# A change to a kernel

A Trainium2 kernel in raw Bass. Each change is traced through the code before it is run; then its result is given, and at the end why.

## The inputs

From the reference program:

~~~python
kernel_name = 'mk_xattn_ffn_d2_seqx_r8_0dfbd4'
~~~

The reference program's inputs, by name, type and shape:

~~~text
x: float32 [4, 256, 256]
ctx_2048: float32 [4, 256, 256]
L0_ffn_router_w: float32 [32, 256]
L0_ffn_router_b: float32 [32]
L0_ffn_gate_w: float32 [32, 192, 256]
L0_ffn_up_w: float32 [32, 192, 256]
L0_ffn_down_w: float32 [32, 256, 192]
L0_ffn_shared_gate_w: float32 [192, 256]
L0_ffn_shared_up_w: float32 [192, 256]
L0_ffn_shared_down_w: float32 [256, 192]
L1_xattn_gamma: float32 []
L1_ffn_gate_w: float32 [8, 256]
L1_ffn_w1: float32 [8, 176, 256]
L1_ffn_w2: float32 [8, 176, 256]
L1_ffn_w3: float32 [8, 256, 176]
L1_ffn_sw1: float32 [352, 256]
L1_ffn_sw2: float32 [352, 256]
L1_ffn_sw3: float32 [256, 352]
~~~

## The kernel

This version passes the check below. Parts that the changes do not touch are left out, as marked.

~~~python
from contextlib import ExitStack
import numpy as np
import concourse.bass as bass
from concourse import mybir
ALU = mybir.AluOpType
ACT = mybir.ActivationFunctionType
AX = mybir.AxisListType
F32 = mybir.dt.float32
F16 = mybir.dt.float16
BF16 = mybir.dt.bfloat16
I32 = mybir.dt.int32
U32 = mybir.dt.uint32
P = 128
BLOCK = 64
# ... lines 15 to 21 left out
HEAD = 32
class Moe:
    def __init__(self, name, E, K, half, shared, n_tok):
        self.name, self.E, self.K, self.J, self.S = name, E, K, half, shared
        most = (n_tok * K + BLOCK * E - 1) // BLOCK
        self.tiles = -(-most // 2)
# ... lines 28 to 30 left out
def mk_xattn_ffn(nc, x, ctx, ctxT, router_w0, router_b0, w_gu0, w_dn0, gamma, router_w1, w_gu1, w_dn1, out):
    NT, _, H = x.shape
    C = H // P
    n_tok = NT * P
    NB = ctx.shape[0]
    HPT = P // HEAD
    nheads = NT * HPT
    SCALE = float(HEAD) ** -0.5
    L0 = Moe("m0", router_w0.shape[2], 4, w_dn0.shape[0], 1, n_tok)
# ... lines 40 to 45 stand in the diff
        def sem(name):
            return es.enter_context(nc.semaphore(name))
        bank = [es.enter_context(nc.psum_tensor(f"bank{i}", [P, 512], F32)) for i in range(8)]
        W_COLS = (L0.S + L0.E) * L0.stride
        arena = sb("arena", [P, W_COLS])
        x_sb = sb("x_sb", [P, NT, H])
# ... lines 52 to 59 stand in the diff
        iota_e = sb("iota_e", [P, L0.E])
        thr = sb("thr", [P, n_tok // BLOCK])
        tokid = sb("tokid", [P, NT])
        gamma_sb = sb("gamma_sb", [P, 1])
        rw0 = sb("rw0", [P, C, L0.E])
        rb0 = sb("rb0", [P, L0.E])
# ... lines 66 to 88 left out
        def routed(name, shape_of, dt=F32, rows=P):
            flat = sb(name, [rows, max(int(np.prod(shape_of(L))) for L in (L0, L1))], dt)
            for L in (L0, L1):
                shape = shape_of(L)
                v = flat[:, 0:int(np.prod(shape))]
                small[L.name][name] = v.rearrange("p (t k) -> p t k", t=shape[0]) if len(shape) == 2 else v
        routed("lg", lambda L: (NT, L.E))
        routed("m16", lambda L: (NT, L.E), BF16)
        for n in ("top", "idxf"):
            routed(n, lambda L: (NT, 8))
        routed("idx", lambda L: (NT, 8), U32)
        for n, dt in (("rw", F32), ("slotf", F32), ("tf", F32), ("pf", F32), ("sloti", I32), ("ti", I32), ("pi", I32),
                      ("back", U32)):
            routed(n, lambda L: (NT, L.K), dt)
        for n in ("s1", "s2"):
            routed(n, lambda L: (NT,))
# ... lines 105 to 111 stand in the diff
        routed("te", lambda L: (L.blocks,), rows=1)
        routed("etab", lambda L: (L.blocks,), I32, rows=1)
        nm = sb("att_nm", [P, 4, 2])
        def part(at, cols):
            return arena[:, at:at + cols], at + cols
        LATE = 4
        late0 = (W_COLS // L0.stride - LATE) * L0.stride
        at = late0
        v_c, at = part(at, NB * C * H)
        c_c, at = part(at, NB * C * H)
        wq, at = part(at, NB * C * H // 2)
# ... lines 123 to 132 left out
        for L, at in ((L0, late0), (L1, L1_SCRATCH_AT)):
# ... lines 134 to 140 left out
            at = max(at, at0)
# ... lines 142 to 152 left out
        at = 0
        _, at = part(at, (L1.S + L1.E) * L1.stride)
        vT, at = part(at, NB * C * H)
        vT = vT.rearrange("p (b k n) -> p b k n", b=NB, k=C)
        k_sb, at = part(at, NT * H)
        k_sb = k_sb.rearrange("p (t n) -> p t n", t=NT)
        pr_sb, at = part(at, 4 * 2 * H)
# ... lines 160 to 166 stand in the diff
        assert at1 <= (L0.S + 3 * EARLY) * L0.stride
        back_rows = {}
        at = BACK_AT
        for L in (L0, L1):
            r, _ = part(at, NT * L.K * H)
            back_rows[L.name] = r.rearrange("p (t k h) -> p t k h", t=NT, k=L.K)
# ... lines 173 to 175 left out
        batch_in = [sem(f"batch_in{b}") for b in range(NB)]
        ctxT_in = sem("ctxT_in")
        kv_in = [sem(f"kv_in{b}") for b in range(NB)]
        q_ready = sem("q_ready")
        small_in = sem("small_in")
        w_shared, w_early, w_late, w1_in = sem("w_shared"), sem("w_early"), sem("w_late"), sem("w1_in")
        consts = sem("consts")
        dve_step = sem("dve_step")
        pool_step = sem("pool_step")
# ... lines 185 to 196 stand in the diff
            m = {n: sem(f"{L.name}_{n}") for n in (
                "xn_ready xn_stored rt_T rt_Tsb logits exp_in exp_out onehots t_done xT_copied gu_second dn_second g_done "
                "sg_ready h_ready ht_done hT_copied d_done y_copied ").split()}
            m["xg_in"] = [sem(f"{L.name}_xg_in{i}") for i in range(BUFS)]
            m["y_stored"] = [sem(f"{L.name}_y_stored{i}") for i in range(BUFS)]
            m["early"] = {n: sem(f"{L.name}_early_{n}") for n in
                          "g_done evacuated h_ready ht_done hT_copied d_done y_copied added".split()}
            m["after"] = {n: sem(f"{L.name}_after_{n}") for n in
                          "g_done evacuated h_ready ht_done hT_copied d_done added".split()}
            m.update(routed_once, nth=1 if L is L0 else 2)
            if L is L0:
                m["rows_in"] = [sem(f"{L.name}_rows_in{i}") for i in range(3)]
# ... lines 209 to 225 stand in the diff
        def inverse_deviation(engine, link, tiles, scale):
            a, b = tiles[0], tiles[-1] + 1
            h, r, w = ve[:, a:b], rstd[:, a:b], nt[:, a:b]
            link(engine.tensor_scalar(h, mv[:, a:b, 1], LN_EPS, -0.5 / scale ** 2, ALU.add, ALU.mult))
            link(engine.tensor_scalar(r.bitcast(I32), h.bitcast(I32), -0.5, float(0x5F3759DF - 2 ** 30 - 2 ** 22),
                                      ALU.mult, ALU.add))
            for _ in range(3):
                link(engine.tensor_tensor(w, h, r, ALU.mult))
                link(engine.tensor_tensor(w, w, r, ALU.mult))
                if engine is nc.vector:
                    link(engine.scalar_tensor_tensor(out=r, in0=w, scalar=1.5, in1=r, op0=ALU.add, op1=ALU.mult))
# ... lines 237 to 243 stand in the diff
                sp.dma_start(x_sb[:, t:t + 2, :], x[t:t + 2].rearrange("t p h -> p t h")).then_inc(batch_in[t // 2], 16)
            n0 = L0.S + L0.E
            def experts(L, a, b, w_gu, w_dn, done):
                w = arena[:, a * L.stride:b * L.stride].rearrange("p (e c) -> p e c", c=L.stride)
                sp.dma_start(w[:, :, 0:L.gu], w_gu[:, a:b, :]).then_inc(done, 16)
# ... lines 249 to 255 stand in the diff
                sp.wait_ge(m["t_done"], s - BUFS + 1)
                sp.dma_start(xg[:, s % BUFS, :], xn_d[L.name][t * P:(t + 1) * P, :]).then_inc(m["rows_in"][s % BUFS], 16)
            def store_tiles(L):
                m = M[L.name]
                for s in range(L.tiles):
                    sp.wait_ge(m["y_copied"], s + 1)
                    sp.dma_start(ys_d[L.name][s * P:(s + 1) * P, :], ysb[:, s % BUFS, :]).then_inc(m["y_stored"][s % BUFS], 16)
                    if L.tiles - BUFS < s + 1 <= L.tiles - BUFS + len(last_work[L.name]):
                        shared_rows(L, s + BUFS)
                    if L is L0 and kv_free <= s + 1 < kv_free + 2 * NB:
                        b, second_half = divmod(s + 1 - kv_free, 2)
                        if second_half:
                            sp.dma_start(vT[:, b], ctxT[b].rearrange("(k p) n -> p k n", p=P)).then_inc(kv_in[b], 16)
# ... lines 269 to 271 left out
                for b in range(BUFS):
                    sp.wait_ge(m["y_stored"][b], 16 * (L.tiles // BUFS))
            sp.wait_ge(ctxT_in, 16)
            experts(L0, 0, L0.S, w_gu0, w_dn0, w_shared)
            for i, a in enumerate(range(L0.S, n0 - LATE, EARLY)):
                if i == 2:
                    sp.wait_ge(xq_ready, 2)
# ... lines 279 to 281 left out
            sp.wait_ge(M["m0"]["t_done"], 1)
            experts(L0, n0 - LATE, n0 - last, w_gu0, w_dn0, w_late)
            sp.wait_ge(M["m0"]["early"]["g_done"], n_early["m0"])
            sp.wait_ge(M["m0"]["after"]["g_done"], n_mid["m0"])
            experts(L0, n0 - last, n0, w_gu0, w_dn0, w_late)
            store_tiles(L0)
            sp.wait_ge(M["m0"]["d_done"], L0.tiles + len(last_work["m0"]))
            for k in range(2):
                sp.wait_ge(*returned(L0, NT - 1, L0.K - 2 + k))
# ... lines 291 to 295 left out
            for t in range(NT):
                sp.wait_ge(out_ready, t + 1)
                sp.dma_start(out[t], x_sb[:, t, :]).then_inc(stored, 16)
            sp.wait_ge(stored, 16 * NT)
        @block.gpsimd
        def _(pool):
            step = [0]
            def link(ins):
                step[0] += 1
                ins.then_inc(pool_step, 1)
                pool.wait_ge(pool_step, step[0])
# ... lines 307 to 329 left out
            pool.wait_ge(stats_ready, 1)
            inverse_deviation(nc.gpsimd, link, range(h), 1.0)
            link(nc.gpsimd.tensor_tensor(nmr[:, 0:h], mv[:, 0:h, 0], rstd[:, 0:h], ALU.mult))
            nc.gpsimd.tensor_scalar(nmr[:, 0:h], nmr[:, 0:h], -1.0, None, ALU.mult).then_inc(ln_ready, 1)
            def early_shared(L):
                q, work = M[L.name]["early"], early_work[L.name]
                for n in range(len(work) + 1):
                    if n < len(work):
                        pool.wait_ge(q["evacuated"], n + 1)
                        if n >= 2:
                            pool.wait_ge(q["ht_done"], n - 1)
                        nc.gpsimd.tensor_tensor(hh[:, n % 2, 0:2 * L.J], sg[:, n % 2, 0:2 * L.J], up[:, n % 2, 0:2 * L.J],
                                                ALU.mult).then_inc(q["h_ready"], 1)
                    if n >= 1:
                        t = work[n - 1][1]
                        pool.wait_ge(q["y_copied"], n)
                        nc.gpsimd.tensor_tensor(x_sb[:, t, :], x_sb[:, t, :], ysb[:, (n - 1) % 2, :],
                                                ALU.add).then_inc(q["added"], 1)
            def gathers(L):
# ... lines 349 to 351 left out
                for s in range(L.tiles):
                    b = s % BUFS
                    if s >= BUFS:
                        pool.wait_ge(m["t_done"], s - BUFS + 1)
# ... lines 356 to 384 stand in the diff
            gather_back(L1)
        @block.scalar
        def _(act):
# ... lines 388 to 390 left out
            act.dma_start(rb0[:], router_b0.to_broadcast([P, L0.E])).then_inc(small_in, 16)
            act.dma_start(rw1[:], router_w1).then_inc(small_in, 16)
            act.dma_start(gamma_sb[:], gamma.to_broadcast([P, 1])).then_inc(small_in, 16)
            def normalise(t, done):
                nc.scalar.activation(xn[:, t, :], x_sb[:, t, :], ACT.Identity, bias=nmr[:, t:t + 1],
                                     scale=rstd[:, t:t + 1]).then_inc(done, 1)
# ... lines 397 to 415 left out
            def early_shared(L, start=0, end=None):
                q, J2, N = M[L.name]["early"], 2 * L.J, len(early_work[L.name])
                for n in range(start, N + 1 if end is None else end):
                    if n >= 1:
                        hT_out(L, q, n - 1)
                    if n < N:
                        act.wait_ge(q["g_done"], n + 1)
                        if n >= 2:
                            act.wait_ge(q["h_ready"], n - 1)
                        nc.scalar.activation(sg[:, n % 2, 0:J2], bank[4 + n % 2][:, 0:J2], ACT.Silu)
                        nc.scalar.activation(up[:, n % 2, 0:J2], bank[4 + n % 2][:, J2:2 * J2],
                                             ACT.Copy).then_inc(q["evacuated"], 1)
                    if L is L0 and n == 0:
                        act.wait_ge(M["m0"]["exp_in"], 1)
                        nc.scalar.activation(small["m0"]["rw"][:], small["m0"]["rw"][:],
                                             ACT.Exp).then_inc(M["m0"]["exp_out"], 1)
                    if n >= 1:
                        act.wait_ge(q["d_done"], n)
                        if n >= 3:
                            act.wait_ge(q["added"], n - 2)
                        nc.scalar.activation(ysb[:, (n - 1) % 2, :], bank[7][:, 0:H], ACT.Copy).then_inc(q["y_copied"], 1)
# ... lines 437 to 447 left out
            def tiles(L):
                m, d = M[L.name], small[L.name]
                top = (L.S + L.E - 1) * L.stride
# ... lines 451 to 484 left out
            early_shared(L0)
            after_shared(L0, 0, n_mid["m0"])
            act.wait_ge(w_early, 32 * -(-(L0.E - LATE) // EARLY))
            tiles(L0)
            def softmax_exp(g):
# ... lines 490 to 516 stand in the diff
            act.wait_ge(M["m1"]["exp_in"], 2)
            for n in ("rw", "lg"):
                nc.scalar.activation(small["m1"][n][:], small["m1"][n][:], ACT.Exp).then_inc(M["m1"]["exp_out"], 1)
            after_shared(L1, n_mid["m1"], len(after_work["m1"]))
        @block.vector
        def _(dve):
            step = [0]
            def link(ins):
                step[0] += 1
                ins.then_inc(dve_step, 1)
                dve.wait_ge(dve_step, step[0])
            V = nc.vector
            def statistics(tiles, arrived=None):
                for t in tiles:
                    if arrived is not None and t % 2 == 0:
                        dve.wait_ge(arrived[t // 2], 16)
                    ins = V.bn_stats(st[:, t, :], x_sb[:, t, :])
                link(ins)
                for t in tiles:
                    ins = V.bn_aggr(mv[:, t, :], st[:, t, :])
                return ins
            def normalise(tiles, done=None):
                for t in tiles:
                    ins = V.tensor_scalar(xn[:, t, :], x_sb[:, t, :], mv[:, t, 0:1], rstd[:, t:t + 1],
                                          ALU.subtract, ALU.mult)
                    if done is not None:
                        ins.then_inc(done, 1)
                return ins
            def layernorm(tiles, done=None):
                link(statistics(tiles))
                inverse_deviation(V, link, tiles, 1.0)
                return normalise(tiles, done)
# ... lines 549 to 554 left out
            V.tensor_reduce(amc[:], ctx16, AX.X, ALU.max, apply_absolute_value=True).then_inc(amc_ready, 1)
# ... lines 556 to 559 left out
            V.tensor_scalar(diag[0:16, :], ident[0:16, 0:16], col16[0:16, :], None, ALU.mult).then_inc(diag_ready, 1)
            def negated_means(a, b, done):
                V.scalar_tensor_tensor(out=nmr[:, a:b], in0=mv[:, a:b, 0], scalar=-1.0, in1=rstd[:, a:b],
                                       op0=ALU.mult, op1=ALU.mult).then_inc(done, 1)
# ... lines 564 to 590 left out
            for t in range(NT):
# ... lines 592 to 600 left out
                if t == NT // 2:
                    dve.wait_ge(x1_ready, NT // 2)
                    statistics(range(NT // 2)).then_inc(stats_ready, 1)
            dve.wait_ge(x1_ready, NT)
# ... lines 605 to 629 stand in the diff
                    V.tensor_tensor(d["lg"][:], d["lg"][:], d["top"][:, :, 0:1].broadcast_to([P, NT, E]),
                                    ALU.subtract).then_inc(m["exp_in"], 1)
                dve.wait_ge(m["counts"], m["nth"])
# ... lines 633 to 639 stand in the diff
                                ALU.is_ge).then_inc(m["cmp"], 1)
                link(V.tensor_scalar(d["startb"][:], bank[3][:, 16:16 + E], float(BLOCK), None, ALU.mult))
                link(V.tensor_tensor(r["base"], bank[2][:, 0:NT * E].rearrange("p (t e) -> p t e", t=NT),
                                     d["startb"][:].unsqueeze(1).broadcast_to([P, NT, E]), ALU.add))
                link(V.tensor_tensor(r["pr"], r["oh"], r["base"].unsqueeze(2).broadcast_to([P, NT, K, E]), ALU.mult))
                link(V.tensor_reduce(d["slotf"][:], r["pr"], AX.X, ALU.add))
# ... lines 646 to 654 left out
                for t in range(NT):
                    w = r["til1"][:, t * K:(t + 1) * K, :]
                    V.tensor_scalar(w, w, tokid[:, t:t + 1], None, ALU.mult)
                    for k in range(K):
                        V.tensor_scalar(r["pos1"][:, t * K + k, :], iota16[:], d["pf"][:, t, k:k + 1], None,
                                        ALU.is_equal).then_inc(m["onehots"], 1)
                dve.wait_ge(m["owner"], m["nth"])
                link(V.tensor_scalar(d["te"][:], bank[1][0:1, 0:L.blocks], float(E - 1), None, ALU.min))
                V.tensor_scalar(d["etab"][:], d["te"][:], float(L.S), float(L.stride), ALU.add,
                                ALU.mult).then_inc(m["table_e"], 1)
                dve.wait_ge(m["tokens"], m["nth"])
                V.tensor_copy(d["tab"][:], bank[0][:, 0:L.tiles]).then_inc(m["table"], 1)
            def after_shared(L, a, b, last=False):
                q, J2, work = M[L.name]["after"], 2 * L.J, after_work[L.name]
                for n in range(a, b + 1):
                    if n < b:
# ... lines 671 to 673 left out
                        V.tensor_tensor(hh[:, n % 2, 0:J2], sg[:, n % 2, 0:J2], bank[4 + n % 2][:, J2:2 * J2],
                                        ALU.mult).then_inc(q["h_ready"], 1)
                    if n > a:
                        t = work[n - 1][1]
                        dve.wait_ge(q["d_done"], n)
                        V.tensor_tensor(x_sb[:, t, :], x_sb[:, t, :], bank[7][:, 0:H], ALU.add).then_inc(q["added"], 1)
# ... lines 680 to 682 left out
            def tiles(L, between=None):
                m, d = M[L.name], small[L.name]
                J2 = 2 * L.J
                top = (L.S + L.E - 1) * L.stride
# ... lines 687 to 699 left out
                def y_copy(s):
                    dve.wait_ge(m["d_done"], s + 1)
                    if s >= L.tiles:
                        t = last_work[L.name][s - L.tiles][1]
                        V.tensor_tensor(x_sb[:, t, :], x_sb[:, t, :], bank[6 + s % 2][:, 0:H],
                                        ALU.add).then_inc(m["y_copied"], 1)
# ... lines 706 to 712 left out
                dve.wait_ge(m["early"]["added"], n_early[L.name])
                every_tile = L.tiles + len(last_work[L.name])
                for s in range(every_tile):
# ... lines 716 to 720 left out
                    V.tensor_tensor(hh[:, s % 2, 0:J2], sg[:, s % 2, 0:J2], bank[2 + s % 2][:, J2:2 * J2],
                                    ALU.mult).then_inc(m["h_ready"], 1)
# ... lines 723 to 730 left out
            def combine(L, t, ready):
                m, d, rows = M[L.name], small[L.name], back_rows[L.name]
# ... lines 733 to 746 left out
            def routed_shares():
                d = small["m0"]
                dve.wait_ge(M["m0"]["exp_out"], 1)
# ... lines 750 to 753 left out
            end = L0.tiles + len(last_work["m0"])
            dve.wait_ge(small_in, 64)
            dve.wait_ge(M["m0"]["early"]["added"], n_early["m0"])
            dve.wait_ge(M["m0"]["after"]["added"], n_mid["m0"])
            tiles(L0, {1: routed_shares})
            def head_max(g):
                dve.wait_ge(s_done, g + 1)
                if g >= 4:
# ... lines 762 to 784 stand in the diff
            head_max(0)
            head_max(1)
# ... lines 787 to 815 stand in the diff
            tiles(L1)
            dve.wait_ge(M["m1"]["early"]["added"], n_early["m1"])
            d = small["m1"]
            dve.wait_ge(M["m1"]["exp_out"], 2)
            link(V.tensor_reduce(d["s2"][:], d["lg"][:], AX.X, ALU.add))
            link(V.reciprocal(d["s2"][:], d["s2"][:]))
# ... lines 822 to 824 left out
        def _(pe):
            T = nc.tensor
            pe.wait_ge(consts, 8)
            pe.wait_ge(amc_ready, 1)
            T.transpose(bank[2][0:16, 0:P], amc[:], ident[:]).then_inc(amcT_done, 1)
            pe.wait_ge(diag_ready, 1)
            T.matmul(bank[3][:, 0:16], ones32[0:16, :], diag[0:16, :], start=True, stop=True).then_inc(amb_done, 1)
# ... lines 832 to 846 left out
            def shared_steps(L, part, a, b, start, end):
                q = M[L.name][part]
                work = (early_work if part == "early" else after_work)[L.name]
                J2 = 2 * L.J
                for n in range(start, end):
                    if n > a:
                        pe.wait_ge(q["h_ready"], n)
                        if n >= 2:
                            pe.wait_ge(q["hT_copied"], n - 1)
                        for h in range(2):
                            ins = T.transpose(bank[6][0:L.J, h * P:(h + 1) * P], hh[:, (n - 1) % 2, h * L.J:(h + 1) * L.J],
                                              ident[:])
                        ins.then_inc(q["ht_done"], 1)
                    if n < b:
                        i, t = work[n]
                        if n >= 2:
                            pe.wait_ge(q["evacuated"], n - 1)
                            pe.wait_ge(q["h_ready"], n - 1)
                        for c in range(C):
                            at = i * L.stride + c * 2 * J2
                            ins = T.matmul(bank[4 + n % 2][:, 0:2 * J2], RS[L.name]["xT"][:, t, c, :],
                                           arena[:, at:at + 2 * J2], start=(c == 0), stop=(c == C - 1))
                        ins.then_inc(q["g_done"], 1)
                    if n > a:
                        pe.wait_ge(q["hT_copied"], n)
                        if n >= 2:
                            pe.wait_ge(q["y_copied" if part == "early" else "added"], n - 1)
                        elif part == "after":
                            pe.wait_ge(M[L.name]["early"]["y_copied"], n_early[L.name])
                        for h in range(2):
                            at = work[n - 1][0] * L.stride + L.gu + h * H
                            ins = T.matmul(bank[7][:, 0:H], hT[0:L.J, (n - 1) % 2, h, :], arena[0:L.J, at:at + H],
                                           start=(h == 0), stop=(h == 1))
# ... lines 880 to 886 stand in the diff
                    for c in range(C):
                        at = ((t % 2) * C + c) * P
                        ins = T.transpose(bank[i % 2][:, at:at + P], xn[:, t, c * P:(c + 1) * P], ident[:])
                ins.then_inc(m["rt_T"], 1)
            def routing(L, rw, w_in, turned=0):
                m, d, r = M[L.name], small[L.name], RS[L.name]
                E, K = L.E, L.K
                for i in range(turned, 2):
                    turn_rows(L, i)
                for i in range(NT // 2):
                    if L is L0 and i == 2:
                        turn_rows(L, 2)
                        turn_rows(L, 3)
                    elif L is L1 and i == 1:
# ... lines 901 to 919 stand in the diff
                ins.then_inc(m["counts"], 1)
                T.matmul(bank[2][:, 0:NT * E], tri16[:], d["m16"][:].rearrange("p t e -> p (t e)"), start=True, stop=False,
                         skip_group_check=True)
                for t in range(NT - 1):
                    n = NT - 1 - t
                    T.matmul(bank[2][:, (t + 1) * E:NT * E], ones16[:],
# ... lines 926 to 943 stand in the diff
                top = (L.S + L.E - 1) * L.stride
                gu2, dn2 = second[L.name]
                pe.wait_ge(m["table_e"], m["nth"])
# ... lines 947 to 960 left out
                def gate_up(s, c, off):
                    if s >= L.tiles:
                        at = off + c * 2 * J2
# ... lines 964 to 966 left out
                    T.matmul(bank[2 + s % 2][0:BLOCK, 0:2 * J2], xT[:, s % 2, c, 0:BLOCK],
                             arena[:, bass.ds(off + c * 2 * J2, 2 * J2)], start=(c == 0), stop=(c == C - 1),
                             tile_position=(0, 0))
# ... lines 970 to 979 left out
                def down(s, off):
# ... lines 981 to 985 left out
                    for a in range(2):
                        if s >= L.tiles:
                            at = off + L.gu + a * H
# ... lines 989 to 991 left out
                        T.matmul(bank[6 + s % 2][0:BLOCK, 0:H], hT[0:L.J, s % 2, a, 0:BLOCK],
                                 arena[0:L.J, bass.ds(off + L.gu + a * H, H)], start=(a == 0), stop=(a == 1),
                                 tile_position=(0, 0))
# ... lines 995 to 1000 left out
                for s in range(every_tile):
# ... lines 1002 to 1014 left out
                    after = weights_of(s + 1) if s + 1 < every_tile else None
# ... lines 1016 to 1024 left out
            def scores(p):
                t = p // 2
                pe.wait_ge(kv_in[t // 2], 32)
                pe.wait_ge(q_ready, t + 1)
                if p >= 2:
                    pe.wait_ge(p_raw, 4 * (p - 1))
                for q in range(2):
                    for g in (2 * p, 2 * p + 1):
                        rows = slice(g % HPT * HEAD, (g % HPT + 1) * HEAD)
# ... lines 1034 to 1037 left out
            def turn_p(g):
                pe.wait_ge(p_raw, 2 * g + 2)
                if g >= 2:
                    pe.wait_ge(pT_ready, g - 1)
                for k in range(2):
                    for q in range(2):
                        ins = T.transpose(bank[4 + g % 2][:, (2 * k + q) * P:(2 * k + q + 1) * P],
# ... lines 1045 to 1064 stand in the diff
            for p in range(nheads // 2):
                turn_p(2 * p)
                turn_p(2 * p + 1)
# ... lines 1068 to 1071 left out
            pe.wait_ge(p_raw, 2 * (nheads - 2))
# ... lines 1073 to 1077 left out
            shared_steps(L1, "after", n_mid["m1"], len(after_work["m1"]), n_mid["m1"], len(after_work["m1"]) + 1)
def kernel(**inputs):
# ... lines 1080 to 1100 left out
    H = x.shape[2]
# ... lines 1102 to 1114 left out
~~~

## The check

Each version is built for the chip and then run in the instruction-level simulator with its race detector on. The run must end, and the outputs must be finite and agree with the reference within bounds. A version can fail by a data race, a semaphore race, a deadlock, NaN or inf, wrong values, a read of memory that it has not written, or a refusal by the build. The simulator fills memory that was never written with NaN and refuses most reads of bytes that still belong to an earlier tile.

## Change 1, to the kernel above

~~~diff
--- before.py
+++ after.py
@@ -40,6 +40,7 @@
     L1 = Moe("m1", router_w1.shape[2], 2, w_dn1.shape[0], 2, n_tok)
     for L in (L0, L1):
         L.stride = L.gu + 2 * H
+    L0.known, L1.known = NT // 2, NT - 2
     with ExitStack() as es:
         def sb(name, shape, dt=F32):
             return es.enter_context(nc.sbuf_tensor(name, shape, dt))
@@ -52,8 +53,8 @@
         xn = sb("xn", [P, NT, H])
         ident = sb("ident", [P, P])
         ident16 = sb("ident16", [P, P], BF16)
-        tri16 = sb("tri16", [P, P], BF16)
-        tri_in16 = sb("tri_in16", [P, P], BF16)
+        tri2 = sb("tri2", [P, 2, P], BF16)
+        tri16, tri_in16 = tri2[:, 0, :], tri2[:, 1, :]
         ones16 = sb("ones16", [P, P], BF16)
         ones32 = sb("ones32", [P, P])
         iota16 = sb("iota16", [P, P], F16)
@@ -105,7 +106,7 @@
         routed("junk", lambda L: (n_tok // BLOCK,))
         for n in ("cnt", "ntc", "endc"):
             routed(n, lambda L: (1,))
-        routed("ntr", lambda L: (P,), BF16)
+        routed("ntr", lambda L: (2, L.E), BF16)
         routed("cmp", lambda L: (L.blocks,), BF16)
         routed("startb", lambda L: (L.E,))
         routed("tab", lambda L: (L.tiles,), U32)
@@ -160,7 +161,9 @@
         pT_sb, at = part(at, 2 * HPT * 2 * H)
         pr_sb = pr_sb.rearrange("p (b q k) -> p b q k", b=4, q=2)
         pT_sb = pT_sb.rearrange("p (b k q) -> p b k q", b=2 * HPT, k=2)
-        inv_sb, at = part(at, H)
+        sum_sb, at = part(at, 2 * 2 * HPT)
+        inv_sb, at = part(at, 2 * 2 * HPT)
+        sum_sb, inv_sb = (s.rearrange("p (b q h) -> p b q h", b=2, q=2) for s in (sum_sb, inv_sb))
         att_sb, at = part(at, H)
         assert at <= L1_SCRATCH_AT
         c_x, at1 = part((L0.S + 2 * EARLY) * L0.stride, NT * H)
@@ -185,12 +188,10 @@
         amc_ready, amcT_done, diag_ready, amb_done = (sem(n) for n in ("amc_ready", "amcT_done", "diag_ready", "amb_done"))
         c_mag, wq_ready, xq_ready, xqT_done, xqT_sb, xp_done, x1_ready = (
             sem(n) for n in ("c_mag", "wq_ready", "xq_ready", "xqT_done", "xqT_sb", "xp_done", "x1_ready"))
-        rows_back = [sem(f"rows_back{i}") for i in range(3)]
-        under_way = {"m0": 2, "m1": 3}
+        rows_back = [sem(f"rows_back{i}") for i in range(2)]
         def returned(L, t, k):
-            j, n = t * L.K + k, under_way[L.name]
-            earlier = NT * L0.K // 2 if L is L1 and j % n < 2 else 0
-            return rows_back[j % n], 16 * (earlier + j // n + 1)
+            j = t * L.K + k + (NT * L0.K if L is L1 else 0)
+            return rows_back[j % 2], 16 * (j // 2 + 1)
         routed_once = {n: sem(f"routing_{n}") for n in "mask counts ntiles starts cmp owner tokens table_e table".split()}
         M = {}
         for L in (L0, L1):
@@ -209,17 +210,18 @@
             M[L.name] = m
         x2_ready, s_done, nm_ready, p_raw, tp_done, pT_ready, av_done, x3_ready = (
             sem(n) for n in ("x2_ready", "s_done", "nm_ready", "p_raw", "tp_done", "pT_ready", "av_done", "x3_ready"))
-        inv_ready, att_ready = sem("inv_ready"), sem("att_ready")
+        inv_ready, att_raw, att_ready = sem("inv_ready"), sem("att_raw"), sem("att_ready")
         stats_ready, rstd_ready = sem("stats_ready"), sem("rstd_ready")
         ln_ready, ln1_done = sem("ln_ready"), sem("ln1_done")
+        chain_ready, last_ready = sem("chain_ready"), sem("last_ready")
         out_ready, stored = sem("out_ready"), sem("stored")
         block = es.enter_context(nc.Block())
         late_tile = (L0.E - LATE) // 2
         kv_free = -(-(L0.full + -(-((L1.S + L1.E) * L1.stride + 2 * NT * H) // L0.stride) - L0.S) // 2)
         assert kv_free + 2 * NB <= L0.tiles
         every = {L.name: [(i, t) for i in range(L.S) for t in range(NT)] for L in (L0, L1)}
-        n_early = {"m0": 4, "m1": 4}
-        n_mid = {"m0": 1, "m1": 3}
+        n_early = {"m0": 4, "m1": 1}
+        n_mid = {"m0": 1, "m1": 1}
         early_work = {n: every[n][:n_early[n]] for n in every}
         last_work = {"m0": every["m0"][n_early["m0"] + n_mid["m0"]:], "m1": []}
         after_work = {n: every[n][n_early[n]:len(every[n]) - len(last_work[n])] for n in every}
@@ -237,7 +239,8 @@
                 else:
                     link(engine.tensor_scalar(w, w, 1.5, None, ALU.add))
                     link(engine.tensor_tensor(r, w, r, ALU.mult))
-        by_pool = {5: ((4, 5), SCALE), 12: ((0, 1), 1.0), 14: ((6, 7), SCALE), 20: ((2, 3), 1.0), 28: ((4, 5), 1.0)}
+        by_pair = {4: (2, 3), 12: (4, 5), 19: (6, 7)}
+        by_pool = {22: (0, 1), 24: (2, 3), 28: (4, 5)}
         @block.sync
         def _(sp):
             for t in range(0, NT, 2):
@@ -249,7 +252,11 @@
                 sp.dma_start(w[0:L.J, :, L.gu:L.stride], w_dn[:, a:b, :]).then_inc(done, 16)
             def store_xn(L):
                 m = M[L.name]
-                sp.wait_ge(m["xn_ready"], NT)
+                if L is L1:
+                    sp.wait_ge(m["xn_ready"], NT - 2)
+                    sp.wait_ge(last_ready, 2)
+                else:
+                    sp.wait_ge(m["xn_ready"], NT)
                 sp.dma_start(xn_d[L.name].rearrange("(t p) h -> p t h", p=P), xn[:]).then_inc(m["xn_stored"], 16)
             def shared_rows(L, s):
                 m, t = M[L.name], last_work[L.name][s - L.tiles][1]
@@ -356,29 +363,27 @@
                     nc.gpsimd.indirect_dma_start(
                         out=xg[:, b, :], out_offset=None, in_=xn_d[L.name],
                         in_offset=bass.IndirectOffsetOnAxis(ap=d["tab"][:, s:s + 1], axis=0)).then_inc(m["xg_in"][b], 16)
-            def gather_back(L, after=None):
+            def gather_back(L):
                 m, d = M[L.name], small[L.name]
                 for b in range(BUFS):
                     pool.wait_ge(m["y_stored"][b], 16 * (L.tiles // BUFS))
                 for t in range(NT):
                     for k in range(L.K):
                         landed, count = returned(L, t, k)
-                        if t * L.K + k >= under_way[L.name]:
+                        if t * L.K + k >= 2:
                             pool.wait_ge(landed, count - 16)
                         nc.gpsimd.indirect_dma_start(
                             out=back_rows[L.name][:, t, k, :], out_offset=None, in_=ys_d[L.name],
                             in_offset=bass.IndirectOffsetOnAxis(ap=d["back"][:, t, k:k + 1], axis=0)
                         ).then_inc(landed, 16)
-                    if after is not None and t == after[0]:
-                        after[1]()
             def deviations(i):
                 pool.wait_ge(stats_ready, i + 2)
-                inverse_deviation(nc.gpsimd, link, *by_pool[sorted(by_pool)[i]])
+                inverse_deviation(nc.gpsimd, link, by_pool[sorted(by_pool)[i]], 1.0)
                 pool.sem_inc(rstd_ready, 1)
             early_shared(L0)
             gathers(L0)
-            gather_back(L0, (5, lambda: deviations(0)))
-            for i in range(1, len(by_pool)):
+            gather_back(L0)
+            for i in range(len(by_pool)):
                 deviations(i)
             early_shared(L1)
             gathers(L1)
@@ -490,27 +495,40 @@
                 act.wait_ge(nm_ready, g + 1)
                 if g >= 4:
                     act.wait_ge(tp_done, g - 3)
+                t, h = divmod(g, HPT)
+                if t >= 2:
+                    act.wait_ge(inv_ready, t - 1)
                 for q in range(2):
                     nc.scalar.activation(pr_sb[:, g % 4, q, :], bank[g % 4][:, q * H:(q + 1) * H], ACT.Exp,
-                                         bias=nm[:, g % 4, q:q + 1]).then_inc(p_raw, 1)
+                                         bias=nm[:, g % 4, q:q + 1],
+                                         accum_out=sum_sb[:, t % 2, q, h:h + 1]).then_inc(p_raw, 1)
             def pT_copy(g):
                 act.wait_ge(tp_done, g + 1)
                 if g >= 2 * HPT:
                     act.wait_ge(av_done, g // HPT - 1)
                 nc.scalar.activation(pT_sb[:, g % (2 * HPT)].rearrange("p k q -> p (k q)"), bank[4 + g % 2][:],
                                      ACT.Copy).then_inc(pT_ready, 1)
-            for g in range(3):
-                softmax_exp(g)
+            def queries(n, tiles):
+                act.wait_ge(chain_ready, n)
+                for t in tiles:
+                    normalise(t, q_ready)
+            queries(1, [0])
+            softmax_exp(0)
+            softmax_exp(1)
+            queries(2, [1])
+            softmax_exp(2)
             for g in range(nheads):
                 pT_copy(g)
                 if g == nheads - 1:
                     router_copies(L1, [0])
                 if g + 3 < nheads:
                     softmax_exp(g + 3)
+                if g in by_pair:
+                    queries(3 + sorted(by_pair).index(g), by_pair[g])
             router_copies(L1, (1, 2))
-            early_shared(L1, 0, 2)
+            early_shared(L1, 0, 1)
             router_copies(L1, [3])
-            early_shared(L1, 2)
+            early_shared(L1, 1)
             after_shared(L1, 0, n_mid["m1"])
             act.wait_ge(w1_in, 96)
             tiles(L1)
@@ -605,25 +623,29 @@
             def routing(L):
                 m, d, r = M[L.name], small[L.name], RS[L.name]
                 E, K = L.E, L.K
-                dve.wait_ge(m["logits"], NT)
-                lg = bank[2][:, 0:NT * E].rearrange("p (t e) -> p t e", t=NT)
                 if L is L0:
                     dve.wait_ge(small_in, 64)
-                    link(V.tensor_tensor(d["lg"][:], lg, rb0[:].unsqueeze(1).broadcast_to([P, NT, E]), ALU.add))
-                else:
-                    link(V.tensor_copy(d["lg"][:], lg))
-                for t in range(NT):
-                    ins = V.max(d["top"][:, t, :], d["lg"][:, t, :])
-                link(ins)
-                for t in range(NT):
-                    ins = V.max_index(d["idx"][:, t, :], d["top"][:, t, :], d["lg"][:, t, :])
-                link(ins)
-                link(V.tensor_copy(d["idxf"][:], d["idx"][:]))
-                link(V.tensor_tensor(r["oh"], iota_e[:, 0:E].unsqueeze(1).unsqueeze(1).broadcast_to([P, NT, K, E]),
-                                     d["idxf"][:, :, 0:K].unsqueeze(3).broadcast_to([P, NT, K, E]), ALU.is_equal))
-                with nc.allow_low_precision(reason="sums of at most one 1"):
-                    V.tensor_reduce(d["m16"][:], r["oh"].rearrange("p t k e -> p t e k"), AX.X,
-                                    ALU.add).then_inc(m["mask"], 1)
+                cut = L.known
+                for a, b, held in ((0, cut, bank[2]), (cut, NT, bank[3])):
+                    n, lg = b - a, held[:, 0:NT * E].rearrange("p (t e) -> p t e", t=NT)
+                    dve.wait_ge(m["logits"], b)
+                    if L is L0:
+                        link(V.tensor_tensor(d["lg"][:, a:b, :], lg[:, a:b, :],
+                                             rb0[:].unsqueeze(1).broadcast_to([P, n, E]), ALU.add))
+                    else:
+                        link(V.tensor_copy(d["lg"][:, a:b, :], lg[:, a:b, :]))
+                    for t in range(a, b):
+                        ins = V.max(d["top"][:, t, :], d["lg"][:, t, :])
+                    link(ins)
+                    for t in range(a, b):
+                        ins = V.max_index(d["idx"][:, t, :], d["top"][:, t, :], d["lg"][:, t, :])
+                    link(ins)
+                    link(V.tensor_copy(d["idxf"][:, a:b, :], d["idx"][:, a:b, :]))
+                    link(V.tensor_tensor(r["oh"][:, a:b], iota_e[:, 0:E].unsqueeze(1).unsqueeze(1).broadcast_to([P, n, K, E]),
+                                         d["idxf"][:, a:b, 0:K].unsqueeze(3).broadcast_to([P, n, K, E]), ALU.is_equal))
+                    with nc.allow_low_precision(reason="sums of at most one 1"):
+                        ins = V.tensor_reduce(d["m16"][:, a:b, :], r["oh"][:, a:b].rearrange("p t k e -> p t e k"), AX.X, ALU.add)
+                ins.then_inc(m["mask"], 1)
                 V.tensor_tensor(d["rw"][:], d["top"][:, :, 0:K], d["top"][:, :, 0:1].broadcast_to([P, NT, K]),
                                 ALU.subtract).then_inc(m["exp_in"], 1)
                 if L is L1:
@@ -633,7 +655,7 @@
                 link(V.tensor_copy(d["cnt"][0:E, :], bank[3][0:E, 0:1]))
                 link(V.tensor_scalar(d["junk"][0:E, :], thr[0:E, :], d["cnt"][0:E, :], None, ALU.is_lt, ALU.add,
                                      accum_out=d["ntc"][0:E, :]))
-                V.tensor_scalar(d["ntr"][0:E, :], ones16[0:E, :], d["ntc"][0:E, :], None, ALU.mult).then_inc(m["ntiles"], 1)
+                V.tensor_scalar(d["ntr"][0:E, :, :], tri2[0:E, :, 0:E], d["ntc"][0:E, :], None, ALU.mult).then_inc(m["ntiles"], 1)
                 dve.wait_ge(m["starts"], m["nth"])
                 link(V.tensor_copy(d["endc"][0:E, :], bank[3][0:E, 8:9]))
                 V.tensor_scalar(d["cmp"][0:E, :], iota16[0:E, 0:L.blocks], d["endc"][0:E, :], None,
@@ -762,23 +784,26 @@
                     dve.wait_ge(p_raw, 2 * g - 6)
                 V.tensor_reduce(nm[:, g % 4, :], bank[g % 4][:].rearrange("p (q k) -> p q k", q=2),
                                 AX.X, ALU.max, negate=True).then_inc(nm_ready, 1)
+            def head_inverses(t):
+                dve.wait_ge(p_raw, 2 * HPT * (t + 1))
+                if t >= 2:
+                    dve.wait_ge(av_done, t - 1)
+                V.reciprocal(inv_sb[:, t % 2], sum_sb[:, t % 2]).then_inc(inv_ready, 1)
             def tile_out(t):
                 dve.wait_ge(av_done, t + 1)
-                V.reciprocal(inv_sb, bank[6 + t % 2][:, H:2 * H]).then_inc(inv_ready, 1)
-                dve.wait_ge(inv_ready, t + 1)
-                V.scalar_tensor_tensor(out=att_sb, in0=bank[6 + t % 2][:, 0:H], scalar=gamma_sb[:], in1=inv_sb,
-                                       op0=ALU.mult, op1=ALU.mult).then_inc(att_ready, 1)
+                V.tensor_scalar(att_sb, bank[6 + t % 2][:, 0:H], gamma_sb[:], None, ALU.mult).then_inc(att_raw, 1)
+                dve.wait_ge(att_raw, t + 1)
+                V.tensor_tensor(att_sb, att_sb, bank[6 + t % 2][:, H:2 * H], ALU.mult).then_inc(att_ready, 1)
                 dve.wait_ge(att_ready, t + 1)
                 V.tensor_tensor(x_sb[:, t, :], x_sb[:, t, :], att_sb, ALU.add).then_inc(x3_ready, 1)
             def take(t):
                 combine(L0, t, x2_ready)
                 dve.wait_ge(x2_ready, t + 1)
             dve.wait_ge(M["m0"]["y_copied"], end)
-            def queries(tiles, deviations=False):
-                if not deviations:
-                    link(statistics(tiles))
-                    inverse_deviation(V, link, tiles, SCALE)
-                normalise(tiles, q_ready)
+            def queries(tiles):
+                link(statistics(tiles))
+                inverse_deviation(V, link, tiles, SCALE)
+                negated_means(tiles[0], tiles[-1] + 1, chain_ready)
             take(0)
             queries([0])
             take(1)
@@ -787,29 +812,29 @@
             queries([1])
             head_max(2)
             head_max(3)
-            between = {0: lambda: take(2), 1: lambda: take(3), 2: lambda: queries([2, 3]), 4: lambda: take(4),
-                       5: lambda: take(5), 12: lambda: take(6), 14: lambda: take(7)}
+            takes = {3: 2, 4: 3, 9: 4, 12: 5, 16: 6, 19: 7}
             for g in range(nheads):
-                if g in between:
-                    between[g]()
+                if g in takes:
+                    take(takes[g])
+                if g in by_pair:
+                    queries(by_pair[g])
                 if g in by_pool:
-                    statistics(by_pool[g][0]).then_inc(stats_ready, 1)
+                    statistics(by_pool[g]).then_inc(stats_ready, 1)
                 if g - 3 in by_pool:
-                    group_tiles, scale = by_pool[g - 3]
                     dve.wait_ge(rstd_ready, sum(k <= g - 3 for k in by_pool))
-                    if scale == SCALE:
-                        queries(group_tiles, True)
-                    else:
-                        normalise(group_tiles, M["m1"]["xn_ready"])
+                    normalise(by_pool[g - 3], M["m1"]["xn_ready"])
                 if g + 4 < nheads:
                     head_max(g + 4)
+                if g % HPT == HPT - 1:
+                    head_inverses(g // HPT)
                 if g % HPT == 2 and g > HPT:
                     t = g // HPT - 1
                     tile_out(t)
                     dve.wait_ge(x3_ready, t + 1)
+            layernorm([NT - 2], last_ready)
             tile_out(NT - 1)
             dve.wait_ge(x3_ready, NT)
-            layernorm([NT - 2, NT - 1], M["m1"]["xn_ready"])
+            layernorm([NT - 1], last_ready)
             routing(L1)
             after_shared(L1, 0, n_mid["m1"])
             dve.wait_ge(w1_in, 96)
@@ -880,7 +905,10 @@
                         ins.then_inc(q["d_done"], 1)
             def turn_rows(L, i):
                 m = M[L.name]
-                pe.wait_ge(m["xn_ready"], 2 * i + 2)
+                if L is L1 and i == NT // 2 - 1:
+                    pe.wait_ge(last_ready, 2)
+                else:
+                    pe.wait_ge(m["xn_ready"], 2 * i + 2)
                 if i >= 2:
                     pe.wait_ge(m["rt_Tsb"], i - 1)
                 for t in (2 * i, 2 * i + 1):
@@ -901,19 +929,20 @@
                         turn_rows(L, 2)
                     elif L is L1 and i == 3:
                         pe.wait_ge(*w_in)
-                        pe.wait_ge(att_ready, NT)
-                        shared_steps(L, "early", 0, n_early[L.name], 0, 2)
+                        shared_steps(L, "early", 0, n_early[L.name], 0, 1)
                         turn_rows(L, 3)
                     pe.wait_ge(m["rt_Tsb"], i + 1)
                     for t in (2 * i, 2 * i + 1):
-                        o = bank[2][:, t * E:(t + 1) * E]
+                        o = bank[2 if t < L.known else 3][:, t * E:(t + 1) * E]
                         for c in range(C):
                             ins = T.matmul(o, r["xT"][:, t, c, :], rw[:, c, :], start=(c == 0), stop=(c == C - 1))
                         ins.then_inc(m["logits"], 1)
                 N = n_early[L.name]
                 pe.wait_ge(*w_in)
-                first = 1 if L is L0 else 3
-                shared_steps(L, "early", 0, N, first - 1, first)
+                if L is L0:
+                    shared_steps(L, "early", 0, N, 0, 1)
+                else:
+                    pe.wait_ge(att_ready, NT)
                 pe.wait_ge(m["mask"], m["nth"])
                 for t in range(NT):
                     ins = T.matmul(bank[3][0:E, 0:1], d["m16"][:, t, :], ones16[:, 0:1], start=(t == 0), stop=(t == NT - 1))
@@ -926,18 +955,20 @@
                              d["m16"][:, t:t + 1, :].broadcast_to([P, n, E]), start=False, stop=(t == NT - 2),
                              skip_group_check=True)
                 pe.wait_ge(m["ntiles"], m["nth"])
-                T.matmul(bank[3][:, 16:16 + E], d["ntr"][0:E, :], tri16[0:E, 0:E], start=True, stop=True)
-                T.matmul(bank[3][0:E, 8:9], tri_in16[0:E, 0:E], d["ntr"][0:E, 0:1], start=True, stop=True).then_inc(m["starts"], 1)
+                T.matmul(bank[3][0:E, 8:9], d["ntr"][0:E, 1, :], ones16[0:E, 0:1], start=True, stop=True)
+                T.matmul(bank[3][:, 16:16 + E], ones16[0:E, :], d["ntr"][0:E, 0, :], start=True, stop=True).then_inc(m["starts"], 1)
                 pe.wait_ge(m["cmp"], m["nth"])
                 T.matmul(bank[1][0:1, 0:L.blocks], ones16[0:E, 0:1], d["cmp"][0:E, :], start=True,
                          stop=True).then_inc(m["owner"], 1)
-                shared_steps(L, "early", 0, N, first, N + 1)
+                shared_steps(L, "early", 0, N, 1, N + 1)
+                begun = 0 if L is L0 else 1
+                shared_steps(L, "after", 0, n_mid[L.name], 0, begun)
                 for a in range(NT * K):
                     pe.wait_ge(m["onehots"], a + 1)
                     ins = T.matmul(bank[0][:, 0:L.tiles], r["pos1"][:, a, :], r["til1"][:, a, :], start=(a == 0),
                                    stop=(a == NT * K - 1))
                 ins.then_inc(m["tokens"], 1)
-                shared_steps(L, "after", 0, n_mid[L.name], 0, n_mid[L.name] + 1)
+                shared_steps(L, "after", 0, n_mid[L.name], begun, n_mid[L.name] + 1)
             def tiles(L):
                 m, d = M[L.name], small[L.name]
                 J2 = 2 * L.J
@@ -1045,20 +1076,21 @@
                                           pr_sb[:, g % 4, q, k * P:(k + 1) * P], ident[:])
                 ins.then_inc(tp_done, 1)
             def values(t):
-                pe.wait_ge(pT_ready, HPT * (t + 1))
+                pe.wait_ge(inv_ready, t + 1)
                 if t >= 2:
                     pe.wait_ge(att_ready, t - 1)
+                for q in range(2):
+                    for h in range(HPT):
+                        T.matmul(bank[6 + t % 2][h * HEAD:(h + 1) * HEAD, H + q * P:H + (q + 1) * P],
+                                 inv_sb[:, t % 2, q, h:h + 1].broadcast_to([P, HEAD]), ident[:], start=True, stop=True,
+                                 tile_position=(0, h * HEAD))
+                pe.wait_ge(pT_ready, HPT * (t + 1))
                 for k in range(2):
                     for h in range(HPT):
                         rows = slice(h * HEAD, (h + 1) * HEAD)
                         at = (t % 2) * P + h * HEAD
-                        T.matmul(bank[6 + t % 2][rows, 0:H], vT[:, t // 2, k, at:at + HEAD], pT_sb[:, (HPT * t + h) % (2 * HPT), k, :],
+                        ins = T.matmul(bank[6 + t % 2][rows, 0:H], vT[:, t // 2, k, at:at + HEAD], pT_sb[:, (HPT * t + h) % (2 * HPT), k, :],
                                  start=(k == 0), stop=(k == 1), tile_position=(0, h * HEAD))
-                for k in range(2):
-                    for h in range(HPT):
-                        rows = slice(h * HEAD, (h + 1) * HEAD)
-                        ins = T.matmul(bank[6 + t % 2][rows, H:2 * H], ones32[:, 0:HEAD], pT_sb[:, (HPT * t + h) % (2 * HPT), k, :],
-                                       start=(k == 0), stop=(k == 1), tile_position=(0, h * HEAD))
                 ins.then_inc(av_done, 1)
             scores(0)
             scores(1)
~~~

### Trace

1. Hunks in order.
 - `L.known` is 4 for m0 and 6 for m1 (NT = 8).
 - `tri16` and `tri_in16` become views of `tri2`; `ntr` becomes (2, E).
 - The arena gains `sum_sb` and `inv_sb` of 16 columns each, in place of H columns.
 - `rows_back` shrinks to two semaphores; new ones are `att_raw`, `chain_ready`, `last_ready`.
 - m1 has `n_early` 1 and `n_mid` 1. `by_pair` and `by_pool` are rescheduled.
 - SP `store_xn` waits differently for L1. Pool loses the callback in `gather_back`.
 - ACT gains `accum_out` and the query normalisation.
 - DVE routing splits over banks 2 and 3. `head_inverses`, `tile_out` and `takes` change.
 - PE changes `turn_rows`, the logits banks, the shared steps, the starts matmuls and `values`.

2. Starts algebra. Old: `ntr` as a [E,128] broadcast against `tri16` gives Σ_e ntc[e]·tri[e,e']. New: `ones16[0:E, :]` against `ntr[:,0,:]` = tri[e,e']·ntc[e] gives the same sum on all 128 rows. The end column uses `ntr[:,1,:]` as stationary with a ones column: Σ_e tri_in[e,m]·ntc[e], again the same. Small tile counts are exact in bf16. Two `start=True` matmuls hit bank 3, columns 8 and 16. Each is a complete group, and a start clears bits but not data (the Trainium skill, PSUM page). `starts` sits on the later matmul. DVE now reads `tri2`; its earlier wait on `counts` follows PE's `wait_ge(consts, 8)`.

3. Gathers. m0: j = 0..31 alternates two semaphores, the last counts being 256. m1 starts at j = 32, count 272. The guard `>= 2` waits for the previous count on that semaphore, so one DMA per semaphore is in flight. m1's first two skip the guard, but DVE's takes consumed the m0 rows before the m1 routing that feeds Pool. SP's `returned(L0, NT-1, K-2+k)` names j = 30 and 31, both semaphores.

4. Query chain. DVE increments `chain_ready` on [0], [1], then at g = 4, 12, 19: values 1..5. ACT waits 1, 2, then 3, 4, 5 after the same g. Scale: `rstd` carries SCALE and `nmr` = -mean·rstd, so Identity gives the old (x-mean)·rstd. `negated_means` follows linked inputs. Does each tile get taken first? Takes 2, 3 come at g = 3, 4; 4, 5 at 9, 12; 6, 7 at 16, 19, each before its pair's statistics.

5. Can ACT stall on the chain while DVE needs ACT?
 - First trips: `softmax_exp(0)` and `(1)` precede `queries(2,[1])`. DVE's `head_max(0)`, `(1)` precede `queries([1])`. The scores for heads 4,5 need p_raw 4 and q_ready 2, both reachable.
 - ACT at g = 4 has issued exp(7), whose nm comes at DVE g = 3. DVE's chain at g = 4 precedes `head_max(8)`, which needs q_ready 3.
 - g = 12: exp(15) needs `head_max(15)` from DVE g = 11.
 - g = 19: exp(22) needs `head_max(22)` from g = 18; heads 24 and up come at g = 20.
 No cycle appears.

6. Softmax sums. ACT writes `sum_sb[:, t%2, q, h]` for heads 4t..4t+3. `head_inverses(t)` waits p_raw 8(t+1), the exact number of exps. Reuse at t = 2 waits inv_ready 1, given at DVE g = 3, while ACT reaches exp(8) at g = 5. `inv_sb` reuse waits av_done t-1, meaning `values(t-2)` is complete. At t = 7, g = 31: p_raw 64 comes from exp(31) at ACT g = 28.

7. PE `values(t)` waits inv_ready t+1. If `values(0)` stood before `scores(3)`, DVE would wait at g = 2 in `head_max(6)` for s_done 7 and never reach the inverses. Their order lies in lines 1068 to 1071, left out. With scores first, p = 1 issues `scores(3)`, DVE passes `head_max(7)`, and inv_ready 1 follows. The same holds for t in the middle, with heads 4t+6 and 4t+7. `tile_out(t)` at g = 4t+6 follows `head_inverses(t)` at 4t+3. The printed lines form no cycle by themselves.

8. Broadcast matmul. Stationary is inv[p] repeated over 32 columns, moving is the identity: out[m,n] = inv[n], placed at columns H + qP in rows 32h. That is the per-query inverse formerly obtained through ones32. Column tile and output start agree at 0/32/64/96. In a quadrant, the two complete groups come before the k = 0 start, and no start falls between k = 0 and k = 1. Bank reuse waits att_ready t-1, after both reads of the bank.

9. `tile_out`: att_raw separates write and read of `att_sb`, att_ready the next, and x3_ready closes the reuse. One PSUM input per instruction is legal.

10. Statistics and normalisation for L1. `by_pool` 22, 24, 28 cover tiles (0,1), (2,3), (4,5), whose `tile_out` came by g = 10, 18, 26. Normalisation falls at g = 25, 27, 31 with rstd_ready 1, 2, 3. Pool waits stats_ready 2, 3, 4. xn_ready ends at 6; tiles 6 and 7 give last_ready 2. `turn_rows(L1,3)` and `store_xn` use those. Tile 6 is finished at g = 30, before `layernorm([NT-2])`. Overwriting `xn` is safe since DVE has passed s_done for all its scores.

11. Routing halves. m0: tiles 0..3 in bank 2, read at logits 4; PE then writes bank 3 only. m1: 0..5 in bank 2, read at logits 6. Bank 3 receives counts only after `mask`, on the last reduce after all reads. Is bank 3 free for m0's logits? At i = 2 `turn_rows(L,3)` has waited xn_ready 8, hence all first-attention outputs. DVE's own program passed `x1_ready, NT` before scratch writes.

12. Shared steps, m1. Early: PE n = 0 before `turn_rows(3)`, n = 1 later; ACT ranges 0..0 and 1..1; Pool h_ready 1, y_copied 1, added 1. Removing the early att_ready wait leaves bank 4 to check: its last copy is pT_copy(30), covered by the pT_ready 32 wait of `values(7)` if that stands earlier (its call is left out). Banks 6 and 7 are touched only at n = 1, after the moved `wait_ge(att_ready, NT)`.

13. After n = 0 now reuses bank 4 and slot 0 right behind early n = 0. Could it overwrite unread data? Early n = 1 made PE wait h_ready 1, so ACT's evacuation is done; ACT waited early d_done 1 before reusing `hT`. `hh` slot 0 is rewritten after g_done of the after part, which completes behind the transposes. Bank 7 waits early y_copied 1. The tail starts at n = 1 in bank 5 with no `n >= 2` wait, but the tiles' `hT_copied` waits should cover it; those are in left-out lines.

14. Weighing. No printed line yields a race, cycle or wrong sum. The riskiest new access is `values` reading `inv_sb`, closed by `wait_ge(inv_ready, t + 1)` and, for reuse, `wait_ge(av_done, t - 1)`. The remaining doubt is a deadlock from the unseen order of `scores` and `values`, and the `accum_out` form on ACT. The forecast is a pass.

Verdict before the run: it passes the check (chance of passing: 80 in 100).

### Result

The version passed the check. It also gave the right result on a Trainium2 chip.

## Why change 1 passed

A near version failed with a data race:

~~~text
PsumBankConflict: PSUM bank conflict (core 0): PE WRITE(bank2) and the earlier DVE READ(bank2) both use PSUM bank 2, partitions 0-31, and nothing orders them: the earlier instruction is DVE instruction #121 and engine PE is only synchronized with DVE instructions through #120.
Prior Instruction I-2972 : DVE TensorTensor wait:S[m0_logits]>=4 out=[dt.float32@lg_set:[[256, 128], [1, 128]]] in=[dt.float32@bank2_set:[[512, 128], [1, 128]], dt.float32@rb0_set:[[32, 128], [0, 4], [1, 32]]] op=AluOpType.add  update:S[dve_step]++1
[cut]
~~~

From that version to this one:

~~~diff
--- before.py
+++ after.py
@@ -41,4 +41,5 @@
     for L in (L0, L1):
         L.stride = L.gu + 2 * H
+    L0.known, L1.known = NT // 2, NT - 2
     with ExitStack() as es:
         def sb(name, shape, dt=F32):
@@ -523,6 +524,6 @@
                 if g + 3 < nheads:
                     softmax_exp(g + 3)
-                if g - 1 in by_pair:
-                    queries(3 + sorted(by_pair).index(g - 1), by_pair[g - 1])
+                if g in by_pair:
+                    queries(3 + sorted(by_pair).index(g), by_pair[g])
             router_copies(L1, (1, 2))
             early_shared(L1, 0, 1)
@@ -623,10 +624,9 @@
                 m, d, r = M[L.name], small[L.name], RS[L.name]
                 E, K = L.E, L.K
-                lg = bank[2][:, 0:NT * E].rearrange("p (t e) -> p t e", t=NT)
                 if L is L0:
                     dve.wait_ge(small_in, 64)
-                cut = NT // 2 if L is L0 else NT - 2
-                for a, b in ((0, cut), (cut, NT)):
-                    n = b - a
+                cut = L.known
+                for a, b, held in ((0, cut, bank[2]), (cut, NT, bank[3])):
+                    n, lg = b - a, held[:, 0:NT * E].rearrange("p (t e) -> p t e", t=NT)
                     dve.wait_ge(m["logits"], b)
                     if L is L0:
@@ -934,5 +934,5 @@
                     pe.wait_ge(m["rt_Tsb"], i + 1)
                     for t in (2 * i, 2 * i + 1):
-                        o = bank[2][:, t * E:(t + 1) * E]
+                        o = bank[2 if t < L.known else 3][:, t * E:(t + 1) * E]
                         for c in range(C):
                             ins = T.matmul(o, r["xT"][:, t, c, :], rw[:, c, :], start=(c == 0), stop=(c == C - 1))
~~~

The easiest place to break was the split routing of m0. DVE now reads the first logits after `dve.wait_ge(m["logits"], b)` with b = 4, while PE goes on to tiles 4 to 7 with no wait for that read.

The near version kept every logit in `bank[2]`. Its message names this pair: a PE write of bank 2 against the DVE TensorTensor that waits for `m0_logits` >= 4. PE was synchronized only through DVE instruction #120, and the read is #121. Tile 4's columns differ from those read, but the rule goes by bank and 32-partition quadrant: the message reports bank 2, partitions 0-31, and the Trainium skill's PSUM page says that disjoint columns still collide.

Here `o = bank[2 if t < L.known else 3]` and the DVE tuples with `bank[2]` and `bank[3]` share one cut, `L.known`: 4 for m0, 6 for m1. The later logits therefore leave the bank being read. Bank 3 is read only at `logits` 8. The next writes of banks 2 and 3, the base sums and counts, follow `pe.wait_ge(m["mask"], m["nth"])`, and `mask` is raised by the last reduce, after both linked reads. The hunk that moves the ACT query call does not touch this pair.

The trace in hindsight. The forecast was right. Step 11 decided it: banks 2 and 3, reads at 4 and 6, counts after `mask`. One phrase there is false: "PE then writes bank 3 only". Before `mask`, only the later logits go there. `turn_rows` writes `bank[i % 2]`, the early step n = 0 writes bank 4, and bank 2 is written again after `mask`. Step 11 also left m1's bank 3 unchecked; `head_inverses(7)` waits for p_raw 64 before `last_ready`, which closes it. Step 14 ranked `inv_sb` as the riskiest access, though the near failure lay in the logits banks. Step 7 (order of `scores` and `values`), step 12 (call of `values(7)`) and step 13 (tail in bank 5, "should cover it") rested on left-out lines. The pass settles the doubts about deadlock and `accum_out`, in the simulator and in the chip run.

To carry over. When a consumer's wait is split so that it reads part of a PSUM bank early, check whether the producer's remaining writes fall in the same bank and quadrant; disjoint columns do not help, a separate bank or a wait does.
